# A change to a kernel

A Trainium2 kernel in Tile. Each change is traced through the code before it is run; then its result is given, and at the end why.

## The inputs

From the reference program:

~~~python
kernel_name = 'mk_gnn_ffn_d1_gnn_r16_0cce89'
~~~

The reference program's inputs, by name, type and shape:

~~~text
x: float32 [3125, 256]
src: int32 [103125]
dst: int32 [103125]
edge_weight1: float32 [103125, 1]
L0_gnn_mW1: float32 [513, 256]
L0_gnn_mb1: float32 [256]
L0_gnn_ln_g: float32 [256]
L0_gnn_ln_b: float32 [256]
L0_gnn_mW2: float32 [256, 256]
L0_gnn_mb2: float32 [256]
L0_gnn_uW1: float32 [512, 256]
L0_gnn_ub1: float32 [256]
L0_gnn_uW2: float32 [256, 256]
L0_gnn_ub2: float32 [256]
L0_ffn_attention_mask: float32 [8, 1, 1, 256]
L0_ffn_wr: float32 [256, 1]
L0_ffn_br: float32 [1]
L0_ffn_w1: float32 [256, 1024]
L0_ffn_b1: float32 [1024]
L0_ffn_w2: float32 [1024, 256]
L0_ffn_b2: float32 [256]
~~~

## The kernel

This version passes the check below. Parts that the changes do not touch are left out, as marked.

~~~python
from contextlib import ExitStack
from itertools import chain
import concourse.bass as bass
import concourse.tile as tile
from concourse import mybir
from concourse._compat import with_exitstack
F32 = mybir.dt.float32
F16 = mybir.dt.float16
I16 = mybir.dt.int16
I32 = mybir.dt.int32
AF = mybir.ActivationFunctionType
ALU = mybir.AluOpType
PSUM = bass.MemoryType.PSUM
DRAM = bass.MemoryType.DRAM
# ... lines 15 to 28 stand in the diff
MAINR = NT * RPT
SPILLR = NS * JR
DUMP = MAINR + SPILLR
# ... lines 32 to 37 stand in the diff
    V = nc.vector
    c = 1 - 2.2e-4
    return [
        lambda: V.tensor_scalar(u.bitcast(I32), v.bitcast(I32), 0.5, float(0x1FBB4F2E - 2 * (1 << 23)),
                                op0=ALU.mult, op1=ALU.add),
        lambda: V.reciprocal(r, u),
        lambda: V.scalar_tensor_tensor(r, v, c / 16, r, op0=ALU.mult, op1=ALU.mult),
        lambda: V.scalar_tensor_tensor(u, u, c, r, op0=ALU.mult, op1=ALU.add),
        lambda: V.reciprocal(r, u),
        lambda: V.scalar_tensor_tensor(r, v, 4.0 / 16, r, op0=ALU.mult, op1=ALU.mult),
        lambda: V.tensor_add(u, u, r),
        lambda: V.reciprocal(r, u),
    ]
def rsqrt(nc, pool, v, P, n, nm):
# ... lines 52 to 58 left out
def constants(tc, g, cp):
    nc = tc.nc
    V = nc.vector
# ... lines 62 to 64 left out
    g.idf = cp.tile([128, 128], F32, name="idf")
    V.tensor_scalar(g.idf, ia, 0.0, None, op0=ALU.is_equal)
    g.idh = cp.tile([128, 128], F16, name="idh")
    V.tensor_copy(g.idh, g.idf)
    g.one = cp.tile([2, 128], F16, name="one")
# ... lines 70 to 73 left out
    pr = cp.tile([128, 2], F32, name="pr")
# ... lines 75 to 77 left out
    V.tensor_add(pr[:, 0:1], pr[:, 0:1], pr[:, 1:2])
    V.tensor_scalar(pr[:, 1:2], pr[:, 0:1], NBN + 0.5, -100.0, op0=ALU.is_gt, op1=ALU.mult)
    V.tensor_add(g.pid, pr[:, 0:1], pr[:, 1:2])
    g.ck = cp.tile([NB, 1], F32, name="ck")
    cb = cp.tile([NB, 1], F32, name="cb")
    iota(nc, g.ck, [[0, 1]], SOFF, -NBN)
    V.tensor_scalar(cb, g.ck, 0.0, None, op0=ALU.is_gt)
    V.tensor_add(g.ck, g.ck, cb)
def w2_prep(tc, g, cp, psum, mW2, mb2, ln_g, ln_b):
    nc = tc.nc
    V = nc.vector
    with tc.tile_pool(name="w2p", bufs=1) as p:
        w = p.tile([128, 2, 256], F32, name="w2w")
        nc.sync.dma_start(w, mW2.rearrange("(c p) n -> p c n", p=128))
# ... lines 92 to 110 stand in the diff
            V.tensor_sub(ws[:, c, :], ws[:, c, :], u)
# ... lines 112 to 118 stand in the diff
    V.tensor_sub(b, b, bh)
    V.tensor_scalar(b, b, g.idf[:2, 1:2], None, op0=ALU.mult)
    r = cp.tile([2, 256], F16, name=nm)
    V.tensor_scalar(r, bh, g.idf[:2, 0:1], None, op0=ALU.mult)
    V.tensor_add(r, r, b)
    return r
def node_prologue(tc, g, P, x, mW1, mb1, Bd, Ad, xhd, hTd):
    nc = tc.nc
    V = nc.vector
    c1, p, ps = P("npc", 1), P("np", 2), P("nps", 2, space=PSUM)
# ... lines 129 to 131 left out
    groups = [(0, 5), (5, 10), (10, 15), (15, 20), (20, 25)]
    nc.sync.dma_start(xa[:, 0:5], xv[:, 0:5])
    for a in range(2):
        nc.sync.dma_start(W[:, :, a], mW1[256 * a:256 * a + 256].rearrange("(c p) n -> p c n", p=128))
    for a, b in groups[1:]:
        nc.sync.dma_start(xa[:, a:b], xv[:, a:b])
    b1 = c1.tile([2, 256], F32, name="b1b")
    nc.sync.dma_start(b1, bass.AP(tensor=mb1.tensor, offset=mb1.offset, ap=[[0, 2], [1, 256]]))
    b1r = two_rows(nc.gpsimd, g, c1, c1, b1, "b1r")
    w = c1.tile([1, 256], F32, name="w1d")
    nc.sync.dma_start(w, mW1[512:513])
    wh = c1.tile([1, 2, 256], F16, name="w1h")
    nc.gpsimd.tensor_copy(wh[:, 0], w)
# ... lines 145 to 151 stand in the diff
    nb = c1.tile([125, 25], F32, name="nnb")
    r1 = c1.tile([125, 25], F32, name="nr1")
    r = c1.tile([125, 25], F32, name="nr")
    H, HT, AB = {}, {}, {}
    def stats(t):
        s6 = p.tile([125, 6], F32, name="s6")
        V.bn_stats(s6, xa[:, t])
        V.bn_aggr(st[:, t], s6)
        for a, b in groups:
            if b == t + 1:
                V.tensor_scalar(v[:, a:b], st[:, a:b, 1], EPS, None, op0=ALU.add)
                u = p.tile([125, 5], F32, name="nu")
                for f in rsqrt_steps(nc, v[:, a:b], u, r[:, a:b]):
# ... lines 165 to 173 left out
    for i in range(28):
        if 1 <= i <= 25:
            tp = ps.tile([128, 2, 125], F32, name="tp", bufs=1)
# ... lines 177 to 216 left out
    for e in range(2):
        nc.sync.dma_start(g.T[64 * e:64 * e + m, k], Ad[e, k * NBN:])
    yield
def mix(parts):
    end = max(n for _, n in parts)
    live = [[f, n / end, 0.0] for f, n in parts]
    while live:
        for x in live:
            x[2] += x[1]
            while x[2] >= 1 - 1e-6 and x[0] is not None:
                x[2] -= 1
                if next(x[0], mix) is mix:
                    x[0] = None
                else:
# ... lines 231 to 237 stand in the diff
    def __init__(self, tc, g, P, src, dst, d2, table):
        self.tc, self.g, self.table = tc, g, table
        self.src = src.rearrange("(p c) -> p c", p=LN)
        self.dst = dst.rearrange("(p c) -> p c", p=LN)
        self.d2 = d2.rearrange("(p c) o -> p (c o)", p=LN)
        nc = tc.nc
        V = nc.vector
        self.c1 = c1 = P("so_c", 1)
        self.w = P("so_w", 1)
        self.mk = P("so_mk", 2)
        self.oh = P("so_oh", 2)
        self.rc = P("so_rc", 2)
        self.A, self.scat, self.n = {}, [], 0
# ... lines 251 to 263 left out
        V.tensor_scalar(self.SL, g.ia, 0.0, None, op0=ALU.is_gt)
# ... lines 265 to 268 left out
        self.on = c1.tile([NB1, NB1], F32, name="on")
# ... lines 270 to 273 left out
        pi = c1.tile([128, NB], I32, name="pi")
        nc.gpsimd.iota(pi, pattern=[[-1, NB]], base=0, channel_multiplier=1)
        self.pat = c1.tile([128, NB], F16, name="pat")
        pt2 = c1.tile([128, NB], F16, name="pt2")
        V.tensor_scalar(self.pat, pi, 0.0, 64.0, op0=ALU.is_equal, op1=ALU.mult)
        V.tensor_scalar(pt2, pi, 64.0, None, op0=ALU.is_equal)
# ... lines 280 to 286 stand in the diff
        R = len(ROUNDS)
        self.kb = c1.tile([NB1, NS], F32, name="kb")
        self.cap = c1.tile([NB1, 1], F32, name="cap")
        self.bst = c1.tile([NB1, R], F32, name="bst")
# ... lines 291 to 293 left out
        iota(nc, kd, [[JR, NS]], DUMP, 0)
        iota(nc, kp[:, 0:1], [[0, 1]], 0, 1)
        V.tensor_scalar(kp[:, 1:2], kp[:, 0:1], float(NB), None, op0=ALU.is_equal)
        V.tensor_scalar(kp[:, 2:3], kp[:, 0:1], float(NB - 1), None, op0=ALU.is_equal)
        V.tensor_sub(kd, kd, self.kb)
        V.scalar_tensor_tensor(self.kb, kd, kp[:, 1:2], self.kb, op0=ALU.mult, op1=ALU.add)
        V.tensor_scalar(self.cap, kp[:, 2:3], float((CAPL - CAP) * RPT), float(CAPR), op0=ALU.mult, op1=ALU.add)
# ... lines 301 to 308 left out
    def psum(self, i):
        return self.pl.tile([128, 512], F32, name="so%d" % i, bufs=self.nbuf[i])
    def prefix(self, x, n, nm):
        V = self.tc.nc.vector
# ... lines 313 to 320 left out
    def slots_len(self, rho):
        return 2 * ((NB + 1) // 2) + 17
    def slots(self, rho):
        g, nc = self.g, self.tc.nc
        V, w = nc.vector, self.w
        s0, s1 = ROUNDS[rho]
        NB1 = NB + 1
        ns = s1 - s0
        C = ns * SC
        ec = min(EC, s1 * SC) - s0 * SC
        cs = slice(s0 * SC, s0 * SC + ec)
        psum = self.psum
# ... lines 333 to 341 left out
        F = a["F"] = w.tile([LN, 4, C], F16, name="fld", bufs=2)
# ... lines 343 to 371 left out
        S = lambda nm: w.tile([NB1, ns], F32, name=nm)
        r = S("r")
        V.tensor_scalar(r, inc[:, :, SC - 1], 1.0 / RUN, (RUN - 1.0) / RUN - 0.375, op0=ALU.mult, op1=ALU.add)
        V.tensor_scalar(r, r, MAGIC, MAGIC, op0=ALU.add, op1=ALU.subtract)
# ... lines 376 to 384 left out
        ST = w.tile([128, C], F16, name="ST")
# ... lines 386 to 390 left out
        V.tensor_scalar(q, q, MAGIC, MAGIC, op0=ALU.add, op1=ALU.subtract)
# ... lines 392 to 394 left out
        V.tensor_tensor(self.car[:, 0:1], self.car[:, 0:1], self.bst[:, rho:rho + 1], op=ALU.max)
        pre = S("pre")
        inr = self.prefix(r, ns, "pr")
        V.tensor_sub(pre, inr, r)
        V.tensor_scalar(pre, pre, self.car[:, 0:1], None, op0=ALU.add)
        V.tensor_add(self.car[:, 0:1], self.car[:, 0:1], inr[:, ns - 1:ns])
        room = S("room")
        V.tensor_scalar(room, pre, self.cap, -1.0, op0=ALU.subtract, op1=ALU.mult)
        V.tensor_scalar(room, room, 0.0, None, op0=ALU.max)
        V.tensor_tensor(room, room, r, op=ALU.min)
        yield
        sr = S("sr")
        V.tensor_sub(sr, r, room)
        ins = self.prefix(sr, ns, "sq")
# ... lines 409 to 415 stand in the diff
        V.tensor_sub(l1, l1, ro)
        V.tensor_add(room, ro, room)
        V.tensor_copy(brk[64:64 + NB], room[:NB])
        V.tensor_sub(l2, ins, sr)
        yield
        V.tensor_scalar(l2, l2, sp[:, 1, 0:1], float(MAINR), op0=ALU.add, op1=ALU.add)
        V.tensor_scalar(l2, l2, self.car[:, 1:2], None, op0=ALU.add)
        V.tensor_sub(l2, l2, room)
# ... lines 424 to 436 stand in the diff
        V.scalar_tensor_tensor(DD[:, :, 1], dh, -128.0, dd, op0=ALU.mult, op1=ALU.add)
        yield
        m = w.tile([LN, C], F32, name="m")
        V.memset(m, float(RUN * JR))
        RQ = []
        for k in range(0, NB + 1, 2):
            ks = range(k, min(k + 2, NB))
            ms = [mk(i) for i in ks]
            for mm, R in RQ:
                V.copy_predicated(m, mm.bitcast(I16), R)
            Rt = psum(1).rearrange("p (h c) -> p h c", h=2)
# ... lines 448 to 454 stand in the diff
        V.tensor_tensor(F[:, 2, :ec], srci[:, :ec], t[:, :ec], op=ALU.add)
        V.tensor_scalar(F[:, 3, :ec], dsti[:, :ec], -float(DOFF), None, op0=ALU.add)
        nc.scalar.copy(F[:, 0, :ec], d2f[:, :ec])
        V.tensor_sub(F[:, 1, :ec], d2f[:, :ec], F[:, 0, :ec])
        yield
        mi, ti = srci, dsti
        lo = a["lo"] = w.tile([LN, C], F16, name="lo", bufs=2)
        co = a["co"] = w.tile([LN, C], F16, name="co", bufs=2)
        V.tensor_copy(mi, m)
        V.tensor_scalar(ti, mi, 2, 127, op0=ALU.logical_shift_right, op1=ALU.bitwise_and)
        V.tensor_copy(lo, ti)
        yield
# ... lines 467 to 472 stand in the diff
        self.tc.nc.vector.tensor_scalar(m, bn, float(k), None, op0=ALU.is_equal)
        return m
    def place_len(self, rho):
        s0, s1 = ROUNDS[rho]
        return 10 * (s1 - s0) + 11
    def place(self, rho):
        tc, nc = self.tc, self.tc.nc
        V = nc.vector
        s0, s1 = ROUNDS[rho]
        ns = s1 - s0
        a = self.A[rho]
        F, lo, co = a["F"], a["lo"], a["co"]
        def half(c0):
            sl = slice(c0, c0 + HC)
            LO = self.oh.tile([LN, 128, HC], F16, name="LO")
            CO = self.oh.tile([LN, 32, HC], F16, name="CO")
            VV = self.oh.tile([LN, 4, 32, HC], F16, name="VV")
            for h in range(2):
                hs = slice(64 * h, 64 * h + 64)
                V.tensor_tensor(LO[:, hs], self.iL[:LN, hs], lo[:, None, sl].to_broadcast([LN, 64, HC]), op=ALU.is_equal)
                if h == 0:
                    yield
            V.tensor_tensor(CO, self.iL[:LN, :32], co[:, None, sl].to_broadcast([LN, 32, HC]), op=ALU.is_equal)
            yield
            for i in range(0, 4, 2):
                V.tensor_tensor(VV[:, i:i + 2], CO[:, None].to_broadcast([LN, 2, 32, HC]),
                                F[:, i:i + 2, None, sl].to_broadcast([LN, 2, 32, HC]), op=ALU.mult)
                if i == 0:
                    yield
            return LO, VV
        def mm(pp, LO, VV, h):
            ps = pp[:, :128].rearrange("p (f c) -> p f c", f=4)
# ... lines 505 to 511 stand in the diff
            for h in range(8):
                nc.tensor.matmul(pd[:, h], cm[:, h * 128:(h + 1) * 128], a["DD"][:, s, :], start=True, stop=True)
            rec = self.rc.tile([128, 32, 4], F16, name="rec", bufs=3)
            nc.scalar.copy(rec, pp[:, :128].rearrange("p (f c) -> p c f", f=4))
            yield
            dx = self.rc.tile([128, 8], F32, name="dx")
            di = self.rc.tile([128, 8], I32, name="di", bufs=3)
# ... lines 519 to 521 left out
        def build():
            pend = None
            for s in range(ns):
# ... lines 525 to 544 left out
        for _ in build():
            yield
        while self.scat:
            yield
    def scatter(self, apart=False):
        if self.scat:
            nc, tc = self.tc.nc, self.tc
            di, rec, h = self.scat.pop(0)
            if not apart:
                nc.gpsimd.memset(self.gap, 0.0)
            i = nc.gpsimd.indirect_dma_start(
                out=self.table, out_offset=bass.IndirectOffsetOnAxis(ap=di[:, h:h + 1], axis=0),
                in_=rec[:, RUN * h:RUN * h + RUN].rearrange("p i w -> p (i w)"), in_offset=None)
            if self.n:
                tc.declare_no_dep(i.ins, group="scatter", reason="distinct rows")
            self.n += 1
            tc.add_to_no_dep_group("scatter", i.ins)
# ... lines 562 to 573 stand in the diff
    a, al = BAND[b] * RPT, (NB - 1) * CAPR + BANDL[b] * RPT
    nc.sync.dma_start(bl[:NB - 1].rearrange("k s f -> k (s f)"),
                      so.table[:(NB - 1) * CAPR].rearrange("(k r) w -> k (r w)", k=NB - 1)[:, a * w:(a + n * RPT) * w])
    nc.sync.dma_start(bl[NB - 1:NB].rearrange("k s f -> k (s f)"),
# ... lines 578 to 590 stand in the diff
        V.tensor_scalar(pln[:, 0, s], bl[:, s, 2], g.ck, None, op0=ALU.add)
        nc.scalar.copy(pln[:, 1:3, s], bl[:, s, 0:2].rearrange("k s f -> k f s"))
        tpt = so.psum(0).bitcast(F16)
        tp = tpt[:, :128].rearrange("p (f k) -> p f k", f=2)[:, :, :NB]
# ... lines 595 to 624 stand in the diff
                self.groups.append((b, a, e - a, a - t0, len(self.pairs)))
                for j in range(a, e, 2):
                    assert j + 1 < e
                    self.pairs.append((y, j - a, j))
# ... lines 629 to 634 stand in the diff
        d = self.G[y] = {}
        x = d["x"] = self.po.tile([128, 1024], F16, name="x")
        pl = self.B[b][0][0:1, o * 128:(o + n) * 128]
        nc.sync.dma_start(x[:, :n * 128], bass.AP(tensor=pl.tensor, offset=pl.offset, ap=[[0, 128], [1, n * 128]]))
    def onehot_t(self, y):
        nc, g = self.nc, self.g
        b, a, n, o, _ = self.groups[y]
        d = self.G[y]
        ot = d["ot"] = self.po.tile([128, 1024], F16, name="ot", bufs=3)
        nc.vector.tensor_scalar(ot[:, :n * 128], d.pop("x")[:, :n * 128], g.pid, None, op0=ALU.is_equal)
        pl = self.B[b][0][1:3, o * 128:(o + n) * 128]
        nc.sync.dma_start(ot[62:64, :n * 128], pl)
        nc.sync.dma_start(ot[126:128, :n * 128], pl)
    def onehot(self, q):
        y, j0, _ = self.pairs[q]
        b, a, n, o, _ = self.groups[y]
        k = min(4, n - j0)
        of = self.po.tile([128, 4, 64], F32, name="of", bufs=3)
# ... lines 653 to 656 left out
    def half(self, q):
        y, j0, _ = self.pairs[q]
        return j0 % 4 == 0, j0 % 4 == 2 or j0 + 2 == self.groups[y][2]
    def pre(self, q):
        y, j0, a = self.pairs[q]
# ... lines 662 to 666 left out
        self.Q[q] = dict(pre=pre)
    def gather(self, q):
        nc, e = self.nc, self.Q[q]
        y, j0, _ = self.pairs[q]
        b, a, n, o, _ = self.groups[y]
        s = e["s"] = self.p.tile([128, 2, 256], F32, name="s", bufs=15)
        nc.scalar.copy(s, e.pop("pre"))
        for j in range(2):
            c = o + j0 + j
            nc.gpsimd.indirect_dma_start(out=s[:, j], out_offset=None, in_=self.Bd,
                                         in_offset=bass.IndirectOffsetOnAxis(ap=self.B[b][2][:, c:c + 1], axis=0),
                                         compute_op=ALU.add)
            self.so.scatter(True)
            if len(self.so.scat) > 8:
                self.so.scatter()
    def silu1(self, q):
# ... lines 683 to 739 stand in the diff
            for c in range(2):
                nc.tensor.matmul(y[:, j], zt[:, 1, c], g.Wh[:, c], start=False, stop=(c == 1))
# ... lines 742 to 785 stand in the diff
        def beside(final=False):
            nonlocal quota
            if final:
                self.so.scatter()
            for i in range(len(side)):
                gen, rate, credit = side[i]
                credit += rate
                while credit >= 1 or final:
                    if final:
                        self.so.scatter()
                    credit -= 1
                    if next(gen, self) is self:
                        credit, gen = -1e9, None
                        break
                side[i] = (gen, rate, credit)
            side[:] = [x for x in side if x[0] is not None]
        for q in range(-LX, self.NP + 6):
            if q in starts:
                if side: print("burst", q, side)
# ... lines 805 to 810 stand in the diff
            if y is not None:
                self.X(y)
            done = do(self.aggr, q - 2) or []
            do(self.mm2, q)
            do(self.pre, q + L0)
# ... lines 816 to 833 stand in the diff
            for st, k in outq:
                if st == 1:
                    self.out2(*k)
                    nxtq.append((2, k))
            outq = nxtq + [(0, k) for k in done]
            y = self.starts.get(q + LX - 3)
            if y is not None:
# ... lines 841 to 848 stand in the diff
        assert not outq and not self.rsq and not side
def spill(tc, g, nrows, table, Td, Bd, aT, mW1):
    nc = tc.nc
    V = nc.vector
    with tc.tile_pool(name="sp0", bufs=1) as p0:
        nf = p0.tile([1, 1], F32, name="nf")
        ni = p0.tile([1, 1], I32, name="ni")
        V.tensor_scalar(nf, nrows, RUN / 128.0, 0.5 - RUN / 256.0, op0=ALU.mult, op1=ALU.add)
        V.tensor_scalar(nf, nf, MAGIC, MAGIC, op0=ALU.add, op1=ALU.subtract)
        V.tensor_copy(ni, nf)
        n = nc.values_load(ni, min_val=0, max_val=SPILLR * RUN // 128)
        with tc.If(n > 0), ExitStack() as ex:
            P = lambda nm, b, **kw: ex.enter_context(tc.tile_pool(name=nm, bufs=b, **kw))
# ... lines 862 to 870 left out
            with tc.For_i(0, n, 1) as i:
                R = p.tile([128, 4], F16, name="R")
# ... lines 873 to 890 left out
                gb = p.tile([128, 256], F32, name="gb")
# ... lines 892 to 900 left out
                st = p.tile([128, 6], F32, name="st")
                mv = p.tile([128, 2], F32, name="mv")
                v = p.tile([128, 1], F32, name="v")
                V.bn_stats(st, s)
                V.bn_aggr(mv, st)
                V.tensor_scalar(v, mv[:, 1:2], EPS, None, op0=ALU.add)
# ... lines 907 to 909 left out
                zt = ps.tile([128, 2, 128], F32, name="zt")
                for c in range(2):
                    nc.tensor.transpose(zt[:, c], z[:, c * 128:(c + 1) * 128], g.idf)
                zh = p.tile([128, 2, 128], F16, name="zh")
                zl = p.tile([128, 2, 128], F16, name="zl")
# ... lines 915 to 921 stand in the diff
                m = p.tile([128, 256], F32, name="m")
                nc.scalar.activation(m, y, AF.Silu)
                oh = p.tile([128, N], F32, name="oh")
                V.tensor_scalar(oh, io, f[:, 5:6], None, op0=ALU.is_equal)
                for c in range(2):
                    for o in range(0, N, 500):
                        k = min(500, N - o)
                        pa = ps.tile([128, 500], F32, name="pa", bufs=2)
                        nc.tensor.matmul(pa[:, :k], m[:, c * 128:(c + 1) * 128], oh[:, o:o + k], start=True, stop=True)
                        V.tensor_add(aT[:, c, o:o + k], aT[:, c, o:o + k], pa[:, :k])
def split16(nc, pool, src, shape, nm):
# ... lines 933 to 937 left out
def node_epilogue(tc, g, aT, exh, hTd, xhd, out, uW1, ub1, uW2, ub2, wr, br, w1, b1, w2, b2):
    nc = tc.nc
    V = nc.vector
    blocks = [(b * 4, 4) for b in range(6)] + [(24, 1)]
    with ExitStack() as ex:
        P = lambda n, b, **kw: ex.enter_context(tc.tile_pool(name=n, bufs=b, **kw))
        c1 = P("ep_c", 1)
# ... lines 945 to 954 left out
        nc.sync.dma_start(wrb, bass.AP(tensor=wr.tensor, offset=wr.offset, ap=[[0, 125], [1, 256]]))
        brb = c1.tile([125, 1], F32, name="brb")
        nc.sync.dma_start(brb, bass.AP(tensor=br.tensor, offset=br.offset, ap=[[0, 125], [1, 1]]))
        fb1 = c1.tile([128, 8], F32, name="fb1")
        nc.sync.dma_start(fb1, b1.rearrange("(c p) -> p c", p=128))
        with tc.tile_pool(name="ep_w", bufs=1) as pw:
# ... lines 961 to 972 left out
        one = c1.tile([1, 128], F16, name="one")
        V.memset(one, 1.0)
        before = c1.tile([125, 125], F32, name="before")
        V.tensor_scalar(before, g.ia[:125, :125], 0.0, None, op0=ALU.is_lt)
        pst, pp = P("ep_st", 2), P("ep_ps", 1, space=PSUM)
        p = exh.enter_context(tc.tile_pool(name="ep_p", bufs=2, side="right"))
        for bt, nt in blocks:
# ... lines 980 to 991 left out
            st = pst.tile([125, 4, 2], F32, name="st")
# ... lines 993 to 1004 left out
            for j in range(nt):
# ... lines 1006 to 1011 left out
                tp = pp.tile([128, 2, 125], F32, name="tp", bufs=2)
# ... lines 1013 to 1017 left out
        V.tensor_scalar(wt, wt, brb, None, op0=ALU.add)
        wrow = c1.tile([125, 25, 125], F32, name="wrow")
        for t0 in range(0, 25, 4):
            n = min(4, 25 - t0)
            tp = pp.tile([125, 4, 125], F32, name="tp", bufs=2)
# ... lines 1023 to 1042 left out
        for bt, nt in blocks:
            n0, n = bt * 125, nt * 125
            hh = p.tile([128, 8, 500], F16, name="hh")
            hl = p.tile([128, 8, 500], F16, name="hl")
# ... lines 1047 to 1074 left out
def gnn_ffn_kernel(ctx, tc, x, src, dst, edge_weight1, mW1, mb1, ln_g, ln_b, mW2, mb2, uW1, ub1, uW2, ub2,
                   wr, br, w1, b1, w2, b2, out):
    nc = tc.nc
    g = Kit()
    pools = lambda ex, **d: lambda n, b, **kw: ex.enter_context(tc.tile_pool(name=n, bufs=b, **{**d, **kw}))
    cp = pools(ctx)("cp", 1)
    dr = pools(ctx)("dr", 1, space=DRAM)
    table = dr.tile([NROWS, 4 * RUN], F16, name="table")
    Bd = dr.tile([N, 256], F32, name="Bd")
    xhd = dr.tile([N, 256], F32, name="xhd")
    Ad = dr.tile([2, N, 256], F16, name="Ad")
    hTd = dr.tile([128, 2, N], F32, name="hTd")
# ... lines 1087 to 1134 stand in the diff
        "L0_gnn_mb2", "L0_gnn_uW1", "L0_gnn_ub1", "L0_gnn_uW2", "L0_gnn_ub2", "L0_ffn_wr", "L0_ffn_br", "L0_ffn_w1",
        "L0_ffn_b1", "L0_ffn_w2", "L0_ffn_b2"]
_OUTS = [((N, D), "float32")]
def kernel(**inputs):
# ... lines 1139 to 1145 left out
    for name in _INS:
        a = _np.ascontiguousarray(inputs[name])
        arrays[f"in_{name}_dram"] = a
        args.append(nc.dram_tensor(f"in_{name}_dram", a.shape, _mybir.dt.from_np(a.dtype), kind="ExternalInput").ap())
    for i, (shape, dtype) in enumerate(_OUTS):
        dt = _mybir.dt.from_np(_np.dtype(dtype))
        args.append(nc.dram_tensor(f"out_{i}_dram", shape, dt, kind="ExternalOutput").ap())
# ... lines 1153 to 1156 left out
~~~

## The check

Each version is built for the chip and then run in the instruction-level simulator with its race detector on. The run must end, and the outputs must be finite and agree with the reference within bounds. A version can fail by a data race, a semaphore race, a deadlock, NaN or inf, wrong values, a read of memory that it has not written, or a refusal by the build. The simulator fills memory that was never written with NaN and refuses most reads of bytes that still belong to an earlier tile. Tile gives a tile its slot at its first write; tiles of one tag take their slots in the order in which the code first writes them, while other ready work may be reordered; a deadlock over slots is found when the kernel is built. The race detector takes semaphore waits and drains, with what follows from them, as order. Queue order serves between TensorE's matmuls and transposes, except in the row-tile case below; on another engine it does not order a compute instruction's write after an earlier compute instruction's read, whatever the distance. It also counts as data races, when nothing orders them, two engines on one PSUM bank and 32-partition quadrant, reads included; two matmuls from different row tiles of one tiling mode into one bank and quadrant; and two Pool instructions in which different Q7 cores both read or both write the same 16 partitions, the cores being counted from each operand's start partition. A wait on an engine's compute instruction covers its earlier compute instructions. Most reads of SBUF or PSUM bytes last written under another tensor's name are refused, padding included.

## Change 1, to the kernel above

~~~diff
--- before.py
+++ after.py
@@ -15,14 +15,16 @@
 N, D, E = 3125, 256, 103125
 EPS = 1e-5
 KK = 1561
-NBN, NB = 62, 51
-CAP, CAPL = 17, 8
+NBN, NB = 61, 52
+HB = NB // 2
+CAP, CAPL = 17, 7
 NT = CAP * (NB - 1) + CAPL
+SR = 64 + NB
 LN, EC = 125, 825
 SC, NS, HC = 30, 28, 15
 ROUNDS = [(0, 4), (4, 12), (12, 20), (20, 28)]
 BAND = [0, 2, 7, 12, CAP]
-BANDL = [0, 0, 2, 4, CAPL]
+BANDL = [0, 2, 3, 4, CAPL]
 RUN, JR = 4, 1024
 RPT = 128 // RUN
 CAPR = CAP * RPT
@@ -32,6 +34,7 @@
 NROWS = DUMP + NS * JR
 MAGIC = 12582912.0
 SOFF, DOFF = 25 * NBN, 1562
+SCALE = 4.0
 class Kit:
     pass
 def rsqrt_steps(nc, v, u, r):
@@ -92,19 +95,19 @@
         gb = p.tile([128, 2, 2], F32, name="w2g")
         nc.scalar.dma_start(gb[:, :, 0], ln_g.rearrange("(c p) -> p c", p=128))
         nc.scalar.dma_start(gb[:, :, 1], ln_b.rearrange("(c p) -> p c", p=128))
-        b2 = p.tile([2, 256], F32, name="w2b")
-        nc.scalar.dma_start(b2, bass.AP(tensor=mb2.tensor, offset=mb2.offset, ap=[[0, 2], [1, 256]]))
+        b2 = p.tile([128, 256], F32, name="w2b")
+        nc.scalar.dma_start(b2, bass.AP(tensor=mb2.tensor, offset=mb2.offset, ap=[[0, 128], [1, 256]]))
         on = p.tile([128, 128], F32, name="w2on")
         V.memset(on, 1.0 / 256)
         ws = p.tile([128, 2, 256], F32, name="w2s")
         for c in range(2):
             V.tensor_scalar(ws[:, c, :], w[:, c, :], gb[:, c, 0:1], None, op0=ALU.mult)
         u = psum(1).rearrange("p (h n) -> p h n", h=2)
-        bc, u = u[:2, 1], u[:, 0]
+        bc, u = u[:, 1], u[:, 0]
         for c in range(2):
             nc.tensor.matmul(u, on, ws[:, c, :], start=(c == 0), stop=(c == 1))
         for c in range(2):
-            nc.tensor.matmul(bc, gb[:, c, 1:2].to_broadcast([128, 2]), w[:, c, :], start=(c == 0), stop=(c == 1))
+            nc.tensor.matmul(bc, gb[:, c, 1:2].to_broadcast([128, 128]), w[:, c, :], start=(c == 0), stop=(c == 1))
         g.Wh = cp.tile([128, 2, 256], F16, name="Wh")
         g.Wl = cp.tile([128, 2, 256], F16, name="Wl")
         for c in range(2):
@@ -112,7 +115,17 @@
         V.tensor_copy(g.Wh, ws)
         V.tensor_sub(g.Wl, ws, g.Wh)
         V.tensor_add(b2, bc, b2)
-        g.bc = two_rows(nc.vector, g, p, cp, b2, "bc")
+        pm = p.tile([128, 2], F32, name="w2m")
+        V.tensor_add(pm[:, 0:1], g.idf[:, 1:2], g.idf[:, 33:34])
+        V.tensor_add(pm[:, 1:2], g.idf[:, 65:66], g.idf[:, 97:98])
+        V.tensor_add(pm[:, 0:1], pm[:, 0:1], pm[:, 1:2])
+        V.tensor_scalar(pm[:, 1:2], pm[:, 0:1], -1.0, 1.0, op0=ALU.mult, op1=ALU.add)
+        bh = p.tile([128, 256], F16, name="w2bh")
+        V.tensor_copy(bh, b2)
+        V.tensor_sub(b2, b2, bh)
+        V.tensor_scalar(b2, b2, pm[:, 0:1], None, op0=ALU.mult)
+        g.bc = cp.tile([128, 256], F16, name="bc")
+        V.scalar_tensor_tensor(g.bc, bh, pm[:, 1:2], b2, op0=ALU.mult, op1=ALU.add)
 def two_rows(V, g, p, cp, b, nm):
     bh = p.tile([2, 256], F16, name=nm + "h")
     V.tensor_copy(bh, b)
@@ -145,7 +158,7 @@
     nc.gpsimd.tensor_sub(wh[:, 1], w, wh[:, 0])
     nc.gpsimd.memset(g.T[:, NB - 1], 0.0)
     for i in range(2):
-        for o in (62, 63):
+        for o in range(NBN, 64):
             nc.sync.dma_start(g.T[64 * i + o:64 * i + o + 1], wh[:, i:i + 1, :].to_broadcast([1, NB, 256]))
     st = c1.tile([125, 25, 2], F32, name="nst")
     v = c1.tile([125, 25], F32, name="nv")
@@ -231,7 +244,7 @@
                     yield
         live = [x for x in live if x[0] is not None]
 def until(so, rho):
-    while "co" not in so.A.get(rho, ()):
+    while "ok" not in so.A.get(rho, ()):
         yield
     yield
 class Sort:
@@ -280,7 +293,7 @@
         V.tensor_add(self.pat, self.pat, pt2)
         self.iL = c1.tile([128, 128, HC], F16, name="iL")
         iota(nc, self.iL, [[1, 128], [0, HC]], 0, 0)
-        self.iJ = c1.tile([116, JR], F16, name="iJ")
+        self.iJ = c1.tile([SR, JR], F16, name="iJ")
         iota(nc, self.iJ, [[1, JR]], 0, 0)
         self.jj = c1.tile([128, 8], F32, name="jj")
         iota(nc, self.jj, [[128, 8]], 0, 1)
@@ -409,7 +422,7 @@
         nc.tensor.matmul(sp[:, 1, 0:1], self.U, ins[:, ns - 1:ns], start=True, stop=True)
         nc.tensor.matmul(sp[:, 2, 0:1], self.on, ins[:, ns - 1:ns], start=True, stop=True)
         l1, l2 = S("l1"), S("l2_")
-        brk = a["brk"] = w.tile([116, ns], F32, name="brk", bufs=2)
+        brk = a["brk"] = w.tile([SR, ns], F32, name="brk", bufs=2)
         V.memset(brk, 1.0e6)
         V.tensor_copy(brk[:NB1], ro)
         V.tensor_add(l1, self.kb[:, s0:s1], pre)
@@ -424,13 +437,13 @@
         V.tensor_add(self.car[:, 1:2], self.car[:, 1:2], sp[:, 2, 0:1])
         nc.tensor.matmul(sp[:, 3], g.idf[:NB1, :NB1], l1, start=True, stop=False)
         nc.tensor.matmul(sp[:, 3], self.nsh, l2, start=False, stop=True)
-        dd = w.tile([116, ns], F32, name="dd")
+        dd = w.tile([SR, ns], F32, name="dd")
         V.memset(dd, 0.0)
         yield
         V.tensor_copy(dd[:NB1], sp[:, 3])
         V.tensor_sub(dd[64:64 + NB], l2[:NB], l1[:NB])
-        DD = a["DD"] = w.tile([116, ns, 2], F16, name="DD", bufs=2)
-        dh = w.tile([116, ns], F32, name="dh")
+        DD = a["DD"] = w.tile([SR, ns, 2], F16, name="DD", bufs=2)
+        dh = w.tile([SR, ns], F32, name="dh")
         V.tensor_scalar(dh, dd, 1.0 / 128, MAGIC, op0=ALU.mult, op1=ALU.add)
         V.tensor_scalar(dh, dh, MAGIC, None, op0=ALU.subtract)
         V.tensor_copy(DD[:, :, 0], dh)
@@ -448,7 +461,7 @@
             RQ = [(mm, Rt[:LN, i % 2, :C]) for i, mm in zip(ks, ms)]
             for i, (mm, R) in zip(ks, RQ):
                 nc.tensor.matmul(R, self.SL[:LN, :LN], mm, start=True, stop=False)
-                nc.tensor.matmul(R, self.pat[:115, i:i + 1].to_broadcast([115, LN]), ST[:115], start=False, stop=True)
+                nc.tensor.matmul(R, self.pat[:SR, i:i + 1].to_broadcast([SR, LN]), ST[:SR], start=False, stop=True)
             yield
         for mm, R in RQ:
             V.copy_predicated(m, mm.bitcast(I16), R)
@@ -467,6 +480,7 @@
         V.tensor_scalar(ti, mi, 9, 2, op0=ALU.logical_shift_right, op1=ALU.logical_shift_left)
         V.tensor_scalar(mi, mi, 3, None, op0=ALU.bitwise_and)
         V.tensor_add(co, ti, mi)
+        a["ok"] = True
         yield
     def mask(self, bn, k, C):
         m = self.mk.tile([LN, C], F16, name="mk", bufs=4)
@@ -505,7 +519,7 @@
             for c in range(HC):
                 nc.tensor.matmul(ps, LO[:, :, c], VV[:, :, :, c], start=(h == 0 and c == 0), stop=(h == 1 and c == HC - 1))
         def finish(s, pp):
-            cm = self.rc.tile([116, JR], F16, name="cm")
+            cm = self.rc.tile([SR, JR], F16, name="cm")
             V.tensor_scalar(cm, self.iJ, a["brk"][:, s:s + 1], None, op0=ALU.is_ge)
             yield
             pd = pp[:, 128:144].rearrange("p (h w) -> p h w", h=8)
@@ -562,12 +576,18 @@
 def band_tiles(b, k):
     T = BAND if k < NB - 1 else BANDL
     return T[b + 1] - T[b]
+def band_order(b):
+    n = band_tiles(b, 0)
+    r = [(k, t) for p in range(HB - 1) for t in range(n) for k in (p, p + HB)]
+    return r + [(k, t) for k in (HB - 1, NB - 1) for t in range(band_tiles(b, k))]
 def load_len(b):
     return 2 + band_tiles(b, 0)
-def load(tc, g, so, pb, dr, b, B):
+def load(tc, g, so, pb, pr, dr, b, B):
     nc = tc.nc
     V = nc.vector
-    n = band_tiles(b, 0)
+    n, nl = band_tiles(b, 0), band_tiles(b, NB - 1)
+    nt = n * (NB - 1) + nl
+    H = HB - 1
     w = RUN * 4
     nm = max(band_tiles(i, 0) for i in range(len(ROUNDS)))
     bl = pb.tile([NB, nm * 128, 4], F16, name="bl")[:, :n * 128]
@@ -578,13 +598,20 @@
                       so.table[al:al + n * RPT].rearrange("(k r) w -> k (r w)", k=1))
     yield
     pln = pb.tile([NB, 3, nm * 128], F16, name="pl")[:, :, :n * 128]
-    Rs = pb.tile([128, NB, n], F16, name="Rs%d" % b)
-    Rd = pb.tile([128, NB, n], I32, name="Rd%d" % b)
-    planes = dr.tile([3, NB * n * 128], F16, name="planes%d" % b)
+    Rs = pr.tile([128, nt], F16, name="Rs%d" % b)
+    Rd = pr.tile([128, nt], I32, name="Rd%d" % b)
+    planes = dr.tile([3, nt * 128], F16, name="planes%d" % b)
+    pv = planes[:, :2 * H * n * 128].rearrange("f (p t a s) -> a f p t s", p=H, t=n, a=2)
     for t in range(n + 1):
         if t:
-            V.tensor_copy(Rs[:, :, t - 1], tp[:, 0])
-            V.tensor_scalar(Rd[:, :, t - 1], tp[:, 1], float(DOFF), None, op0=ALU.add)
+            V.tensor_copy(Rs[:, :2 * H * n].rearrange("q (p t a) -> q t a p", p=H, t=n)[:, t - 1],
+                          tp[:, 0].rearrange("q (a p) -> q a p", a=2)[:, :, :H])
+            V.tensor_scalar(Rd[:, :2 * H * n].rearrange("q (p t a) -> q t a p", p=H, t=n)[:, t - 1],
+                            tp[:, 1].rearrange("q (a p) -> q a p", a=2)[:, :, :H], float(DOFF), None, op0=ALU.add)
+            for k, o, m in ((H, 2 * H * n, n), (NB - 1, (2 * H + 1) * n, nl)):
+                if t - 1 < m:
+                    V.tensor_copy(Rs[:, o + t - 1:o + t], tp[:, 0, k:k + 1])
+                    V.tensor_scalar(Rd[:, o + t - 1:o + t], tp[:, 1, k:k + 1], float(DOFF), None, op0=ALU.add)
         if t == n:
             break
         s = slice(t * 128, t * 128 + 128)
@@ -595,30 +622,39 @@
         nc.tensor.transpose(tp[:, 1], bl[:, s, 3], g.idh[:NB, :NB])
         nc.tensor.transpose(tp[:, 0], pln[:, 0, s], g.idh[:NB, :NB])
         if t == n - 1:
-            nc.sync.dma_start(planes.rearrange("f (k s) -> k f s", k=NB), pln)
-        yield
-    B[b] = (planes, Rs.rearrange("p k t -> p (k t)"), Rd.rearrange("p k t -> p (k t)"))
+            for f in range(3):
+                for i in range(2):
+                    nc.sync.dma_start(pv[i, f], pln[i * HB:i * HB + H, f].rearrange("p (t s) -> p t s", t=n))
+            o = 2 * H * n * 128
+            nc.sync.dma_start(planes[:, o:o + n * 128].rearrange("f (k s) -> k f s", k=1), pln[H:HB])
+            if nl:
+                nc.sync.dma_start(planes[:, o + n * 128:].rearrange("f (k s) -> k f s", k=1), pln[NB - 1:NB, :, :nl * 128])
+        yield
+    B[b] = (planes, Rs, Rd)
     yield
 class Pipe:
     L0, L1, LZ = 18, 13, 6
     LX = 23
-    def __init__(self, tc, g, so, P, Bd, aT, B):
-        self.tc, self.nc, self.g, self.so, self.Bd, self.aT, self.B = tc, tc.nc, g, so, Bd, aT, B
+    RG = 8
+    def __init__(self, tc, g, so, P, Bd, B):
+        self.tc, self.nc, self.g, self.so, self.Bd, self.B = tc, tc.nc, g, so, Bd, B
         self.po = P("ml_o", 2)
         self.p = P("ml_p", 2)
         self.pst = P("ml_st", 3)
+        c = P("ml_c", 1)
         self.pp = P("ps_pre", 1, space=PSUM)
         self.py = P("ps_y", 2, space=PSUM)
         self.pa = P("ps_a", 2, space=PSUM)
-        self.bank = P("ps_t", 1, space=PSUM).tile([128, 2, 256], F32, name="bank")
-        self.G, self.Q, self.rsq, self.AG = {}, {}, [], {}
+        self.ag = c.tile([128, HB, 256], F32, name="agg")
+        self.sb = [c.tile([128, 2 * self.RG, 32], F16, name="sb%d" % i) for i in range(2)]
+        for t in self.sb:
+            self.nc.gpsimd.memset(t, 0.0)
+        self.G, self.Q, self.S, self.rsq, self.AG = {}, {}, {}, [], {}
         self.T, self.pairs, self.groups, self.first = [], [], [], []
         for b in range(len(ROUNDS)):
             t0 = len(self.T)
             self.first.append((len(self.pairs), len(self.groups)))
-            for k in range(NB):
-                n = band_tiles(b, k)
-                self.T += [(b, k, t, n) for t in range(n)]
+            self.T += [(b, k, t, band_tiles(b, k)) for k, t in band_order(b)]
             for a in range(t0, len(self.T), 8):
                 e = min(a + 8, len(self.T))
                 y = len(self.groups)
@@ -629,6 +665,8 @@
         assert len(self.T) == NT
         self.NP = len(self.pairs)
         self.starts = {x[4]: y for y, x in enumerate(self.groups)}
+    def band(self, q):
+        return self.groups[self.pairs[q][0]][0]
     def X(self, y):
         nc = self.nc
         b, a, n, o, _ = self.groups[y]
@@ -683,57 +721,62 @@
         s = self.Q[q]["s"]
         self.nc.scalar.activation(s, s, AF.Silu)
     def stats(self, q):
-        y, j0, _ = self.pairs[q]
-        if j0 == 0:
-            self.G[y]["st"] = self.pst.tile([128, 4, 2, 3], F32, name="st")
-        self.nc.vector.bn_stats(self.G[y]["st"][:, j0 // 2].rearrange("p a b -> p (a b)"),
+        z, i = q // self.RG, q % self.RG
+        if i == 0:
+            self.S[z] = dict(st=self.pst.tile([128, self.RG, 2, 3], F32, name="st"))
+        self.nc.vector.bn_stats(self.S[z]["st"][:, i].rearrange("p a b -> p (a b)"),
                                 self.Q[q]["s"].rearrange("p t f -> p f t"))
-        if j0 + 2 == self.groups[y][2]:
-            self.rsq += self.rs_ops(y)
-    def rs_ops(self, y):
-        V, d, n = self.nc.vector, self.G[y], self.groups[y][2]
+        if i == self.RG - 1 or q == self.NP - 1:
+            self.rsq += self.rs_ops(z, 2 * i + 2)
+    def rs_ops(self, z, n):
+        V, nc, d = self.nc.vector, self.nc, self.S[z]
         m2 = d["st"].rearrange("p a b c -> p (a b) c")[:, :n, 2]
-        v, u, r = (self.pst.tile([128, 8], F32, name=c)[:, :n] for c in ("v", "u", "r"))
+        v, u, r = (self.pst.tile([128, 2 * self.RG], F32, name=c)[:, :n] for c in ("v", "u", "r"))
         d["r"] = r
-        return [lambda: V.tensor_scalar(v, m2, 1.0 / 256, EPS, op0=ALU.mult, op1=ALU.add)] + rsqrt_steps(self.nc, v, u, r) + \
-            [lambda: d.update(ready=True)]
+        sb = self.sb[z % 2][:, :n]
+        k = -(-n // 4)
+        def turn():
+            d["sT"] = self.pst.tile([128, self.RG // 2, 128], F16, name="sT", bufs=2)
+            nc.sync.dma_start_transpose(d["sT"][:, :k], self.sb[z % 2].rearrange("p t f -> p (t f)")[:, :k * 128])
+        return [lambda: V.tensor_scalar(v, m2, SCALE * SCALE / 256, SCALE * SCALE * EPS, op0=ALU.mult, op1=ALU.add)] + \
+            rsqrt_steps(nc, v, u, r) + \
+            [lambda: V.tensor_copy(sb[:, :, 0:2], u[:, :, None].to_broadcast([128, n, 2])),
+             lambda: V.tensor_sub(sb[:, :, 2], u, sb[:, :, 0]), turn]
     def pop(self, n):
         for _ in range(min(n, len(self.rsq))):
             self.rsq.pop(0)()
-    def high(self, q, eng, j):
+    def high(self, q, eng):
         e = self.Q[q]
-        y, j0, _ = self.pairs[q]
-        assert self.G[y]["ready"]
-        if "hl" not in e:
-            if self.half(q)[0]:
-                self.hl = self.p.tile([128, 4, 2, 256], F16, name="hl")
-            e["hlt"] = self.hl
-            e["hl"] = self.hl[:, j0 % 4:j0 % 4 + 2]
-        r = self.G[y]["r"][:, j0 + j:j0 + j + 1]
+        j = self.pairs[q][1] % 4
+        if self.half(q)[0]:
+            self.hl = self.p.tile([128, 4, 2, 256], F16, name="hl")
+        e["hlt"] = self.hl
+        h = self.hl[:, j:j + 2, 0]
         if eng == "a":
-            self.nc.scalar.activation(e["hl"][:, j, 0], e["s"][:, j], AF.Copy, scale=r)
+            self.nc.scalar.activation(h, e["s"], AF.Copy, scale=SCALE)
         else:
-            self.nc.vector.tensor_scalar(e["hl"][:, j, 0], e["s"][:, j], r, None, op0=ALU.mult)
+            self.nc.vector.tensor_scalar(h, e["s"], SCALE, None, op0=ALU.mult)
     def low(self, q):
         e = self.Q[q]
-        y, j0, _ = self.pairs[q]
-        for j in range(2):
-            self.nc.vector.scalar_tensor_tensor(e["hl"][:, j, 1], e["s"][:, j], self.G[y]["r"][:, j0 + j:j0 + j + 1],
-                                                e["hl"][:, j, 0], op0=ALU.mult, op1=ALU.subtract)
+        j = self.pairs[q][1] % 4
+        h = e["hlt"][:, j:j + 2]
+        self.nc.vector.scalar_tensor_tensor(h[:, :, 1], e.pop("s"), SCALE, h[:, :, 0], op0=ALU.mult, op1=ALU.subtract)
         if self.half(q)[1]:
-            j0 = j0 % 4
-            n = j0 + 2
+            n = j + 2
             zt = self.p.tile([128, 4, 2, 2, 128], F16, name="zt", bufs=3)
             self.nc.sync.dma_start_transpose(zt[:, :n].rearrange("p t h c e -> p (t h c) e"),
                                              e["hlt"][:, :n].rearrange("p t h f -> p (t h f)"))
             for i in range(0, n, 2):
-                self.Q[q - (j0 - i) // 2]["zt"] = zt[:, i:i + 2]
+                self.Q[q - (j - i) // 2]["zt"] = zt[:, i:i + 2]
     def mm2(self, q):
         nc, e, g = self.nc, self.Q[q], self.g
         y = e["y"] = self.py.tile([128, 2, 256], F32, name="y")
         for j in range(2):
+            i = 2 * (q % self.RG) + j
+            o = 32 * (i % 4)
+            sT = self.S[q // self.RG]["sT"][:, i // 4]
             zt = e["zt"][:, j]
-            nc.tensor.matmul(y[:, j], g.one, g.bc, start=True, stop=False)
+            nc.tensor.matmul(y[:, j], sT[o:o + 3], g.bc[o:o + 3], start=True, stop=False, tile_position=(o, 0))
             for c in range(2):
                 nc.tensor.matmul(y[:, j], zt[:, 0, c], g.Wh[:, c], start=False, stop=False)
                 nc.tensor.matmul(y[:, j], zt[:, 0, c], g.Wl[:, c], start=False, stop=False)
@@ -742,44 +785,51 @@
     def silu2(self, q):
         e = self.Q[q]
         e["m"] = self.p.tile([128, 2, 256], F32, name="m")
-        self.nc.scalar.activation(e["m"], e["y"], AF.Silu)
+        for j in range(2):
+            i = 2 * (q % self.RG) + j
+            self.nc.scalar.activation(e["m"][:, j], e["y"][:, j], AF.Silu, scale=self.S[q // self.RG]["r"][:, i:i + 1])
     def aggr(self, q):
         nc, e = self.nc, self.Q.pop(q)
         y, j0, a = self.pairs[q]
         done = []
         for j in range(2):
             b, k, t, n = self.T[a + j]
-            if t == 0:
-                self.AG[k] = self.pa.tile([128, 256], F32, name="ag")
-            o = (t % 2) * 64
-            nc.tensor.matmul(self.AG[k][o:o + 64], e["of"][:, j, :], e["m"][:, j], start=(t < 2), stop=(t >= n - 2))
+            p, o = k % HB, 64 * (k // HB)
+            if p not in self.AG:
+                self.AG[p] = self.pa.tile([128, 256], F32, name="ag"), []
+            ag, seen = self.AG[p]
+            nc.tensor.matmul(ag[o:o + 64], e["of"][:, j, :], e["m"][:, j], start=(t == 0), stop=(t == n - 1))
             if t == n - 1:
-                done.append((b, k))
+                seen.append(k)
+                if len(seen) == sum(band_tiles(b, i) > 0 for i in (p, p + HB)):
+                    done.append((b, p))
         return done
-    def out1(self, b, k):
-        ags = self.AG[k, "s"] = self.p.tile([128, 256], F32, name="ags")
-        self.nc.scalar.copy(ags, self.AG.pop(k))
-    def out2(self, b, k):
-        ags = self.AG.pop((k, "s"))
-        tp = self.AG[k, "t"] = self.bank[:, 0].rearrange("p (c n) -> p c n", c=2)
+    def out1(self, b, p):
+        V = self.nc.vector
+        ag, seen = self.AG.pop(p)
+        m = 64 * len(seen)
+        o = self.ag[:m, p]
+        if b == 0:
+            V.tensor_copy(o, ag[:m])
+        else:
+            V.tensor_add(o, o, ag[:m])
+        return b == len(ROUNDS) - 1
+    def out2(self, b, p):
         for c in range(2):
-            self.nc.tensor.transpose(tp[:, c], ags[:, c * 128:(c + 1) * 128], self.g.idf)
-    def out3(self, b, k):
-        V, tp = self.nc.vector, self.AG.pop((k, "t"))
-        n = min(NBN, N - k * NBN)
-        o = self.aT[:, :, k * NBN:k * NBN + n]
-        if (BAND if k < NB - 1 else BANDL)[b] == 0:
-            V.tensor_copy(o, tp[:, :, 0:n])
-        else:
-            V.tensor_add(o, o, tp[:, :, 0:n])
-        V.tensor_add(o, o, tp[:, :, 64:64 + n])
-    def run(self, streams):
+            self.nc.tensor.transpose(self.bank[:, c, :128], self.ag[:, p, c * 128:(c + 1) * 128], self.g.idf)
+    def out3(self, b, p):
+        for i in range(2):
+            a = (p + i * HB) * NBN
+            n = min(NBN, N - a)
+            self.nc.scalar.copy(self.aT[:, :, a:a + n], self.bank[:, :, 64 * i:64 * i + n])
+    def run(self, streams, sorted_):
         ok = lambda q: 0 <= q < self.NP
         outq = []
         def do(f, q, *a):
             if ok(q):
                 return f(q, *a)
         L0, L1, LZ, LX = self.L0, self.L1, self.LZ, self.LX
+        last = len(ROUNDS) - 1
         starts = {self.first[b][0] - LX: b for b in range(len(ROUNDS))}
         side, quota = [], 0.0
         end = 0
@@ -805,6 +855,8 @@
                 while side:
                     beside(True)
                 b = starts[q]
+                if b == last:
+                    sorted_()
                 nxt = self.first[b + 1][0] - LX if b + 1 < len(ROUNDS) else self.NP
                 side = [(gen, pieces / (frac * (nxt - q) - 2), 0.0) for gen, pieces, frac in streams[b]]
             y = self.starts.get(q + LX)
@@ -816,18 +868,15 @@
             nxtq = []
             do(self.gather, q + L0 - 1)
             do(self.silu2, q - 1)
-            if ok(q + LZ):
-                self.high(q + LZ, "a", 0)
-                if self.groups[self.pairs[q + LZ][0]][0] < len(ROUNDS) - 1:
-                    self.high(q + LZ, "a", 1)
+            if ok(q + LZ) and self.band(q + LZ) < last:
+                self.high(q + LZ, "a")
             do(self.silu1, q + L1)
-            for st, k in outq:
-                if st == 0:
-                    self.out1(*k)
-                    nxtq.append((1, k))
             self.pop(1)
             do(self.low, q + LZ - 1)
             self.pop(2)
+            for st, k in outq:
+                if st == 0 and self.out1(*k):
+                    nxtq.append((1, k))
             for st, k in outq:
                 if st == 2:
                     self.out3(*k)
@@ -841,8 +890,8 @@
                 self.onehot_t(y)
             if ok(q + 1) and self.half(q + 1)[0]:
                 self.onehot(q + 1)
-            if ok(q + LZ) and self.groups[self.pairs[q + LZ][0]][0] == len(ROUNDS) - 1:
-                self.high(q + LZ, "v", 1)
+            if ok(q + LZ) and self.band(q + LZ) == last:
+                self.high(q + LZ, "v")
             self.pop(2)
             beside()
             do(self.stats, q + L1 - 1)
@@ -915,7 +964,7 @@
                 V.tensor_copy(zh, zt)
                 V.tensor_sub(zl, zt, zh)
                 y = ps.tile([128, 256], F32, name="y")
-                nc.tensor.matmul(y, g.one, g.bc, start=True, stop=False)
+                nc.tensor.matmul(y, g.one, g.bc[:2], start=True, stop=False)
                 for j, (a, b) in enumerate(((zh, g.Wh), (zh, g.Wl), (zl, g.Wh))):
                     for c in range(2):
                         nc.tensor.matmul(y, a[:, c], b[:, c], start=False, stop=(j + c == 3))
@@ -1087,48 +1136,51 @@
     Td = dr.tile([128, NB, 256], F16, name="Td")
     constants(tc, g, cp)
     nsp = cp.tile([1, 1], F32, name="nsp")
-    exr = ExitStack()
-    g.T = pools(exr, side="right")("ptt", 1).tile([128, NB, 256], F16, name="T")
-    aT = cp.tile([128, 2, N], F32, name="aT")
+    g.T = pools(ctx, side="right")("ptt", 1).tile([128, NB, 256], F16, name="T")
     R = len(ROUNDS)
-    with ExitStack() as exs:
-        P = pools(exs)
-        so = Sort(tc, g, P, src, dst, edge_weight1, table)
-        pb = P("ml_b", 1)
-        B = {}
-        with ExitStack() as ex:
-            P = pools(ex)
-            so.pl, so.nbuf = P("so_ps0", 1, space=PSUM), (1, 3)
-            pro = node_prologue(tc, g, P, x, mW1, mb1, Bd, Ad, xhd, hTd)
-            with tc.manual_schedule():
-                next(pro)
-                for _ in mix([(chain(so.slots(0), so.place(0)), so.slots_len(0) + so.place_len(0)), (pro, 29)]):
-                    so.scatter()
-                w2_prep(tc, g, cp, so.psum, mW2, mb2, ln_g, ln_b)
-                s1 = so.slots(1)
-                for _ in range(so.slots_len(1) // 2 - load_len(0)):
-                    next(s1)
-                for _ in load(tc, g, so, pb, dr, 0, B):
-                    next(s1)
-        with ExitStack() as ex:
-            P = pools(ex)
-            so.pl, so.nbuf = P("so_ps", 1, space=PSUM), (1, 1)
-            pipe = Pipe(tc, g, so, P, Bd, aT, B)
-            streams = []
-            for b in range(R):
-                st = []
-                left = so.slots_len(1) - so.slots_len(1) // 2 if b == 0 else 0
-                if b + 2 < R:
-                    st.append((chain(s1, so.slots(b + 2)), left + so.slots_len(b + 2), 0.95))
-                if b + 1 < R:
-                    st.append((chain(until(so, b + 1), so.place(b + 1), range(4), load(tc, g, so, pb, dr, b + 1, B)),
-                               so.place_len(b + 1) + 4 + load_len(b + 1) + left * 3 // 2, 0.95))
-                streams.append(st)
-            with tc.manual_schedule():
-                pipe.run(streams)
+    exs = ExitStack()
+    so = Sort(tc, g, pools(exs, side="right"), src, dst, edge_weight1, table)
+    pb = pools(exs, side="right")("ml_b", 1)
+    exm = ExitStack()
+    P = pools(exm)
+    pr = P("ml_r", 1)
+    B = {}
+    with ExitStack() as ex:
+        P = pools(ex)
+        so.pl, so.nbuf = P("so_ps0", 1, space=PSUM), (1, 3)
+        pro = node_prologue(tc, g, P, x, mW1, mb1, Bd, Ad, xhd, hTd)
+        with tc.manual_schedule():
+            next(pro)
+            for _ in mix([(chain(so.slots(0), so.place(0)), so.slots_len(0) + so.place_len(0)), (pro, 29)]):
+                so.scatter()
+            w2_prep(tc, g, cp, so.psum, mW2, mb2, ln_g, ln_b)
+            s1 = so.slots(1)
+            for _ in range(so.slots_len(1) // 2 - load_len(0)):
+                next(s1)
+            for _ in load(tc, g, so, pb, pr, dr, 0, B):
+                next(s1)
+    pipe = Pipe(tc, g, so, pools(exm), Bd, B)
+    so.pl, so.nbuf = pools(exs)("so_ps", 1, space=PSUM), (1, 2)
+    streams = []
+    for b in range(R):
+        st = []
+        left = so.slots_len(1) - so.slots_len(1) // 2 if b == 0 else 0
+        if b + 2 < R:
+            st.append((chain(s1, so.slots(b + 2)), left + so.slots_len(b + 2), 0.95))
+        if b + 1 < R:
+            st.append((chain(until(so, b + 1), so.place(b + 1), range(4), load(tc, g, so, pb, pr, dr, b + 1, B)),
+                       so.place_len(b + 1) + 4 + load_len(b + 1) + left * 3 // 2, 0.95))
+        streams.append(st)
+    def sorted_():
         nc.vector.tensor_copy(nsp, so.car[0:1, 1:2])
+        exs.close()
+        pipe.aT = pools(ctx, side="right")("ml_t", 1).tile([128, 2, N], F32, name="aT")
+        pipe.bank = pools(exm)("ps_t", 1, space=PSUM).tile([128, 2, 256], F32, name="bank")
+    with tc.manual_schedule():
+        pipe.run(streams, sorted_)
+    aT = pipe.aT
+    exm.close()
     spill(tc, g, nsp, table, Td, Bd, aT, mW1)
-    exr.close()
     with ExitStack() as exh:
         node_epilogue(tc, g, aT, exh, hTd, xhd, out, uW1, ub1, uW2, ub2, wr, br, w1, b1, w2, b2)
 _INS = ["x", "src", "dst", "edge_weight1", "L0_gnn_mW1", "L0_gnn_mb1", "L0_gnn_ln_g", "L0_gnn_ln_b", "L0_gnn_mW2",
~~~

### Trace

1. The diff, hunk by hunk.
- Constants: NBN 61, NB 52, HB 26, CAPL 7, NT = 17·51+7 = 874, SR 116, BANDL [0,2,3,4,7], SCALE 4.
- `w2_prep`: `b2`, `bc` on 128 partitions; `g.bc` becomes [128,256] F16, masked by `pm`.
- `node_prologue`: `g.T` rows 61..63 take `wh`.
- `until`/`slots`: new flag "ok".
- 116 renamed SR; the `pat`/`ST` matmul reads 116 rows, not 115.
- `band_order`, `load`: pair-interleaved order; `Rs`, `Rd` in pool `pr`; `planes` DMAs.
- `Pipe.__init__`: SBUF `ag`, `sb`; `bank` moved.
- `stats`/`rs_ops`: groups of RG=8 pairs; `turn` transposes `sb` into `sT`.
- `high`/`low`: constant scale.
- `mm2`: row-tiled bias matmul. `silu2`: scale `r`.
- `aggr`, `out1..3`: two buckets per PSUM tile.
- `run`, `spill` (`g.bc[:2]`), main: pool lifetimes, `so_ps` nbuf (1,2), `sorted_`.

2. Counts. 51·61 = 3111, so the last bucket holds 14 nodes. Band sizes n = 2,5,5,5 and nl = 2,1,1,3 give nt = 104, 256, 256, 258, total 874 = NT. All are even, so `assert j + 1 < e` holds. NP = 437; `first` = 0, 52, 180, 308. `band_order` gives 25·n·2 + n + nl = 51n + nl, and agrees with the `Rs` layout "(p t a)" followed by offsets `2*H*n` and `(2*H+1)*n`. `tp` is `[:, :128]` split f=2, 64 wide, holding NB=52. SOFF = 25·61 = 1525; `ck` spans 1525 down to 1525−51·61 = −1586, integers that F16 holds exactly.

3. `w2_prep`. `pm[:,0]` is 1 on partitions 1, 33, 65, 97. `g.bc` is the residual there and `bh` elsewhere: rows o, o+1, o+2 = hi, lo, hi. `sb` columns 0,1,2 = u_hi, u_hi, u_lo. The product is u·bias to split precision. `bc` and `u` share a bank, but each group is finished before the next `start`, and clearing bits leaves data intact. `spill` reads `g.bc[:2]` = hi, lo, as before.

4. Arithmetic. With v = 16(var+eps), the first Newton step gives u = 2c·sqrt-scale quantities: estimate u0 ≈ √v/4, `r = v·c/16/u0`, u ≈ √v/2; then `r = v·(4/16)/u` ≈ √v/2, u ≈ √v, r = 1/√v. So u = 4·std. y = u·bias + 4s·W; `silu2` multiplies by r: bias + sW/std. The mean vanishes through the centred `ws`. The formula matches.

5. Is `ST[:SR]` row 115 written? `ST` is [128,C]; its writes lie in lines left out. Rows 64..64+NB−1 grow to 115 with NB, consistent with the old 115 = 64+51. `pat` is 128 rows. The rows of `g.T`: with `g.pid`, the `NBN + 0.5` threshold lets pid 61 through, while `onehot_t` overwrites only `ot[62:64]`. The `pr` lines 75 to 77 are left out. The `ck` shift (`cb`) and old value NBN=62 with threshold 62.5 suggest an offset by one; not decidable here. `g.T` row 61 is written by `range(NBN, 64)`, so no unwritten read arises there.

6. `sT`. `sb` is memset whole, so `turn` reads written bytes. Last group: z = 54, pairs 432..436, i = 4, n = 10, k = 3; `mm2` reads i//4 ≤ 2. Stale columns 10, 11 of `sb` are finite and unused. Trace order: `stats(q+12)` for the last pair 8z+7 runs at the end of iteration 8z−5. The queue has 1+8+3 = 12 entries; pops are 1+2+2 = 5 per iteration among printed lines: iterations 8z−4, 8z−3, 8z−2 drain it. `mm2(8z)` at iteration 8z finds "sT". `sT` bufs=2: z+1 is written near 8z+6, z−1 was last read at 8z−1. `r` of `pst` bufs 3 fits likewise. All transposes issue from `nc.sync`, one stream.

7. `mm2` row tiles. `y` is [128,2,256] F32, 2048 bytes per partition: one bank, both halves j=0,1 in it. For q%8 = 0: j=0 gives i=0, o=0; j=1 gives i=1, o=32. For q%8 = 1: o = 64, 96. The bias matmul has K=3 at `tile_position=(o, 0)`, M=128, so it writes all four quadrants. Each `mm2` thus issues two matmuls of the same tiling mode (32-row), from different row tiles, into one bank and the same quadrants. The Trainium skill, page "PSUM — Partial Sum Buffer", says different row tiles may not touch one bank at the same time and software must synchronise them; disjoint columns do not help. Does anything order them? Between them lie six full 128-row matmuls into `y[:, 0]`, all on TensorE, ordered by queue only. The check refuses queue order across row tiles of one tiling mode in one bank and quadrant, and names this pair explicitly. The j=1 matmul waits on no TensorE instruction: its inputs `sT` and `g.bc` are the ones j=0 used, and its output lies in the tile already allocated. Tile gives two TensorE instructions queue order alone. No semaphore sits between them, so the pair collides in the detector at q=0 and on every later pair. The old bias matmul used rows 0..1 for both j, a single row tile, which is why it was clean. Across tiles the reuse of a `y` slot is ordered through the release after `silu2`.

8. `aggr`. Buckets p and p+26 use partitions 0..63 and 64..127 of one `ag` tile: different quadrants, column tiles, so each `start=(t == 0)` clears only its own bits. Every band has nl > 0, so `seen` reaches 2 and m = 128; `self.ag[:, p]` is fully written at b=0 before `out2` reads it. The key p is popped by `out1` long before the next band reuses it. `out3`: p=25, i=1 gives a = 3111, n = 14; all of `aT` is covered, written by ScalarE from `bank`.

9. PSUM banks. `ps_pre` 1 (if `pre` keeps one buffer; its line is left out), `ps_y` 2, `ps_a` 2, `so_ps` 1+2 = 3: total 8. `bank` opens after `exs.close()` frees three. `sorted_` runs at q = 308−23 = 285, after the side streams are drained; the first `out2` belongs to band 3, later than q=308. `so.scatter` after the close needs `scat` empty, and `place` ends with `while self.scat: yield`.

10. SBUF. New: `ag` 26·1024 = 26,624 bytes; `aT` (25,000 bytes) is deferred until the sort pools close; `ags` is gone. During the prologue `aT` is absent. The total cannot be formed from the printed lines. Whether closing a pool inside `manual_schedule` builds is unknown builder behaviour and carries no weight here.

11. Weighing. Layout, arithmetic and slot counts close. The row-tile pair of step 7 is present in the first `mm2`, on every schedule, and before any output comparison. A build refusal (tile position 96, space, pool closing) would come earlier but no printed line shows it. The version is expected to fail with a PSUM bank conflict between the two bias matmuls into `y`.

Verdict before the run: it fails with a data race (chance of passing: 25 in 100).

### Result

The version failed with a data race.

~~~text
PsumBankConflict: PSUM bank conflict (core 0): PE WRITE(y_2992) and the earlier PE WRITE(y_2992) both use PSUM bank 1, partitions 0-31, and nothing orders them: the earlier instruction is PE instruction #1350 and engine PE is only synchronized with PE instructions through #1314. PSUM collision: two Tensor Engine matmuls from different row tiles (stationary operands at SBUF partitions 0 and 32, tiling mode 32x128) write the same PSUM bank quadrant (partitions 0-127 and 0-127) without ordering. The PE array runs different row tiles of one tiling mode concurrently; on trn2 this is NRT error 1004 (PSUM_COLLISION) at 4 or more fp32 columns per matmul and silently wrong sums at 1-2 columns.
Prior Instruction I-2993 :  PE Matmult out=[dt.float32@y_2992_set:[[512, 128], [1, 256]]] in=[dt.float16@bc_1885_set:[[256, 3], [1, 256]], dt.float16@sT_2889_set:[[512, 3], [1, 128]]] start_tensor_calc=True stop_tensor_calc=False tile_size=(32, 128) tile_position=(0, 0) ldweights=False 
Current Instruction I-3000 :  PE Matmult out=[dt.float32@y_2992_set+256:[[512, 128], [1, 256]]] in=[dt.float16@bc_1885_set+8192:[[256, 3], [1, 256]], dt.float16@sT_2889_set+16384:[[512, 3], [1, 128]]] start_tensor_calc=True stop_tensor_calc=False tile_size=(32, 128) tile_position=(32, 0) ldweights=False 
~~~

## Trying a fix

Step 7 found this. I-2993 and I-3000 are the bias matmuls for `j` = 0 and 1 of the first `mm2`, at `tile_position` (0, 0) and (32, 0), both in bank 1. A repair can give both halves of one `y` tile the same row tile.

~~~diff
--- before.py
+++ after.py
@@ -734,13 +734,21 @@
         v, u, r = (self.pst.tile([128, 2 * self.RG], F32, name=c)[:, :n] for c in ("v", "u", "r"))
         d["r"] = r
-        sb = self.sb[z % 2][:, :n]
-        k = -(-n // 4)
+        sb = self.sb[z % 2].rearrange("p (c r) f -> p r c f", r=4)
+        k = n // 4
+        parts = [(sb[:, :k], u[:, :4 * k].rearrange("p (r c) -> p r c", c=4), k, 4)]
+        if n % 4:
+            parts.append((sb[:, k:k + 1, :n % 4], u[:, 4 * k:n].rearrange("p (r c) -> p r c", r=1), 1, n % 4))
+        def put():
+            for s, w, a, b in parts:
+                V.tensor_copy(s[:, :, :, 0:2], w[:, :, :, None].to_broadcast([128, a, b, 2]))
+        def rest():
+            for s, w, a, b in parts:
+                V.tensor_sub(s[:, :, :, 2], w, s[:, :, :, 0])
         def turn():
             d["sT"] = self.pst.tile([128, self.RG // 2, 128], F16, name="sT", bufs=2)
-            nc.sync.dma_start_transpose(d["sT"][:, :k], self.sb[z % 2].rearrange("p t f -> p (t f)")[:, :k * 128])
+            nc.sync.dma_start_transpose(d["sT"], self.sb[z % 2].rearrange("p t f -> p (t f)"))
         return [lambda: V.tensor_scalar(v, m2, SCALE * SCALE / 256, SCALE * SCALE * EPS, op0=ALU.mult, op1=ALU.add)] + \
             rsqrt_steps(nc, v, u, r) + \
-            [lambda: V.tensor_copy(sb[:, :, 0:2], u[:, :, None].to_broadcast([128, n, 2])),
-             lambda: V.tensor_sub(sb[:, :, 2], u, sb[:, :, 0]), turn]
+            [put, rest, turn]
     def pop(self, n):
         for _ in range(min(n, len(self.rsq))):
@@ -774,6 +782,6 @@
         for j in range(2):
             i = 2 * (q % self.RG) + j
-            o = 32 * (i % 4)
-            sT = self.S[q // self.RG]["sT"][:, i // 4]
+            o = 32 * (i // 4)
+            sT = self.S[q // self.RG]["sT"][:, i % 4]
             zt = e["zt"][:, j]
             nc.tensor.matmul(y[:, j], sT[o:o + 3], g.bc[o:o + 3], start=True, stop=False, tile_position=(o, 0))
~~~

Index `i` now lies in slot 4·(i%4) + i//4 of `sb`, so both `j` share row tile i//4; reuse of a `y` bank waits for `silu2`. Space and the 12 queue entries are unchanged. The last group, n = 10, splits into 8 and 2, and all four chunks are transposed from memset storage. Risks are the four-dimensional operands and whatever the first fault hid: values at NBN = 61, or the later pool turnover. Chance of passing: 71 in 100.

The patched version passed the check.

The run confirms that giving both bias matmuls of one `y` tile the row tile `i // 4` removes the conflict, in the simulator only, as the patched version was not run on a chip. The patch cures the fault and adds no wait. It gives up little: the last group transposes four chunks instead of three and writes its `sb` slots in two parts. The `parts` split for n = 10 was not tested alone.

## Why change 1 failed

The deciding rule is in the check's text: queue order serves between TensorE's matmuls and transposes, except between two matmuls from different row tiles of one tiling mode into one bank and quadrant. The Trainium skill, page "PSUM — Partial Sum Buffer", agrees. Before the change both bias matmuls read rows 0 and 1 of `g.one` and `g.bc`, hence one row tile.

That page reports error 1004 when such writes overlap. Whether six 128-row matmuls in between keep them apart on a chip was not run.

The trace in hindsight. Step 7 decided it, with the right pair and the right rule. One printed figure is wrong and does not matter here: step 2 ends `ck` at 1525 on the high side, but `V.tensor_add(g.ck, g.ck, cb)` adds 1 to its positive entries, so it spans 1526 down to −1586, which F16 still holds exactly. The result settles the doubts of steps 9 to 11: `tile_position` 96, SBUF space, the PSUM bank total and `exs.close()` inside `manual_schedule` all built. The patched version leaves `pid`, `ST[:SR]` and `aggr` alone and passes, so the open points of step 5 and the reading of step 8 held in the simulator. Step 4's estimate u0 ≈ √v/4 was asserted, not derived. Step 5 rested on left-out lines (`pr`, the writes of `ST`), step 6 on the printed pops only, and step 9 on the unseen buffer count of `pre`.

To carry over. When a change puts matmuls in different row tiles, for example with a `tile_position` that varies with a loop index, list the row tile of every such matmul that writes one PSUM bank and quadrant. Two different row tiles of one tiling mode there need an order that does not rest on the queue, such as a semaphore wait, even at disjoint columns; otherwise give the outputs separate banks or quadrants, or lay the operands out so that both use one row tile.
